# A change to a kernel

A Trainium2 kernel in raw Bass. Each change is traced through the code before it is run; then its result is given, and at the end why.

## The inputs

From the reference program:

~~~python
kernel_name = 'mk_flamingo_gated_d1_seqx_r4_3b7e6b'
~~~

The reference program's inputs, by name, type and shape:

~~~text
x: float32 [32, 112, 256]
ctx_1024: float32 [32, 375, 256]
g_xattn: float32 [1]
g_ffn: float32 [1]
L0_xattn_Wq: float32 [256, 256]
L0_xattn_bq: float32 [256]
L0_xattn_Wk: float32 [256, 256]
L0_xattn_bk: float32 [256]
L0_xattn_Wv: float32 [256, 256]
L0_xattn_bv: float32 [256]
L0_xattn_Wo: float32 [256, 256]
L0_xattn_bo: float32 [256]
L0_ffn_w_router: float32 [8, 256]
L0_ffn_w1: float32 [8, 256, 352]
L0_ffn_w2: float32 [8, 352, 256]
L0_ffn_w3: float32 [8, 256, 352]
~~~

## The kernel

This version passes the check below. Parts that the changes do not touch are left out, as marked.

~~~python
import concourse.bass as bass
from concourse import mybir
from concourse.alu_op_type import AluOpType as ALU
from contextlib import ExitStack
def flamingo(nc, x, ctx_kv, g_xattn, g_ffn, Wq, bq, Wk, bk, Wv, bv, Wo, bo, w_router, w1, w2, w3, out):
    f32, f32r, i32, bf16 = mybir.dt.float32, mybir.dt.float32r, mybir.dt.int32, mybir.dt.bfloat16
    ACT, AX = mybir.ActivationFunctionType, mybir.AxisListType
    B, SQ, EMB = x.shape
    SK = ctx_kv.shape[2]
    HEADS, HD = 16, EMB // 16
    KC = 3
    KW = SK // KC
    P = 128
    DC = EMB // P
    PAIRS = HEADS // 2
    SKP = SK + 1
    QW = 2 * SQ
    KQ = SKP + QW
    LN_EPS = 1e-5
    ONE_ROW = 96
    NSLOT = 3
    NX = 16
    GB = 4
    NG = B // GB
    NE, _, F = w1.shape
    TOK = B * SQ
    TOP = 2
    FC = (F + P - 1) // P
    TILES = TOP * TOK // P + NE - 1
    PER_E = TOK // P
    ROWS = (NE * PER_E + NE) * P
    TW = 64
    NS = 3
    NXG, NY = 6, 4
    NI = 10
    xn_dram = nc.dram_tensor("xn_scratch", (TOK + P, EMB), f32, kind="Internal").ap()
    table = nc.dram_tensor("slot_table", (ROWS, 2), i32, kind="Internal").ap()
    ctx = ExitStack()
    late = ExitStack()
    with ctx, late:
        def sb(name, shape, dt=f32):
            return ctx.enter_context(nc.sbuf_tensor(name, shape, dt))
        def sem(name):
            return ctx.enter_context(nc.semaphore(name))
        ident = sb("ident", [P, P])
        head_rows, q_mask = sb("head_rows", [P, 8]), sb("q_mask", [P, 2])
        wq_sb, wk_sb, wv_sb, wo_sb = (sb(n, [P, DC, EMB]) for n in ("wq_sb", "wk_sb", "wv_sb", "wo_sb"))
        bq_sb, bk_sb = sb("bq_sb", [P, DC]), sb("bk_sb", [P, DC])
        bv_col, bo_sb = sb("bv_col", [P, DC]), sb("bo_sb", [SQ, EMB])
        gates_in, tanh_g = sb("gates_in", [SQ, 2]), sb("tanh_g", [SQ, 2])
        bo_gated = sb("bo_gated", [SQ, EMB])
        wr_sb, wr_t = sb("wr_sb", [NE, EMB]), sb("wr_t", [P, DC, NE])
# ... lines 53 to 60 left out
        KLO, QHI, KHI, QLO = 0, SKP, KQ, KQ + SKP
        v_sb = sb("v_sb", [KW, NSLOT, KC, HEADS, 32])
# ... lines 63 to 73 left out
        both = sb("both", [SQ, GB, NE], bf16)
# ... lines 75 to 81 left out
        before, ones = sb("before", [SQ, SQ], bf16), sb("ones", [SQ, SQ], bf16)
# ... lines 83 to 91 left out
        split = late.enter_context(nc.sbuf_tensor("split", [P, 2, DC, 2 * KQ], f32r))
        stack = late.enter_context(nc.sbuf_tensor("stack", [ONE_ROW + 1, NSLOT, PAIRS, KQ], f32r))
# ... lines 94 to 99 left out
        ps = ctx.enter_context(nc.psum_tensor("ps", [P, 8, 512], f32))
        MAXB, EXPB, PVB, BA, BB_, BC = 0, 2, 4, 5, 6, 7
        XTB, AB, BB, HTB, YB = 0, 1, 2, 3, 4
        s_ident, s_heads, s_rows = sem("s_ident"), sem("s_heads"), sem("s_rows")
        s_wk, s_wq, s_wv, s_wo, s_bo, s_gate, s_wr = (sem(n) for n in ("s_wk", "s_wq", "s_wv", "s_wo", "s_bo", "s_gate", "s_wr"))
        s_x = [sem(f"s_xload{n}") for n in range(4)]
# ... lines 106 to 112 left out
        s_split0, s_one, s_vpad = sem("s_split0"), sem("s_one"), sem("s_vpad")
# ... lines 114 to 116 left out
        s_q_ps, s_q_raw, s_qhi, s_qlo = (sem(n) for n in ("s_q_ps", "s_q_raw", "s_qhi", "s_qlo"))
# ... lines 118 to 139 left out
        FIRST, LAST = -3, B
        LG, RK = 384, 400
        UNITS = [list(range(n, n + GB)) for n in range(0, B - GB, GB)] + [[B - 4, B - 3, B - 2], [B - 1]]
        NU = len(UNITS)
        def placed_before(u):
            return TOP * sum(len(UNITS[n]) for n in range(u % 2, u, 2))
        def wait(eng, s, v):
            if v > 0:
                eng.wait_ge(s, v)
        def live(n):
            return n if 0 <= n < B else None
        def xrow(n):
            return xa[:, n % NX, :]
        def bc_e(ap):
            return ap.rearrange("p (b o) -> p b o", o=1).broadcast_to([SQ, GB, NE])
        def bc_b(ap):
            return ap.rearrange("p (o e) -> p o e", o=1).broadcast_to([SQ, GB, NE])
        block = ctx.enter_context(nc.Block())
        @block.sync
        def _(sp):
            def load_ctx(b):
                wait(sp, s_v_ps, KC * (b - NSLOT + 1))
                sp.dma_start(ctx_t[:, b % NSLOT, :, :], ctx_kv[b, :, :].rearrange("(c p) s -> p c s", p=P)).then_inc(s_ctx[b % NSLOT], 16)
            def load_x(g):
                if g >= 4:
                    wait(sp, s_xn2, GB * (g - 3))
                    for n in range(GB):
                        wait(sp, s_x2st[n], 16 * (g - 3))
                sp.dma_start(xa[:, GB * g % NX:GB * g % NX + GB, :], x[GB * g:GB * g + GB, :, :].rearrange("b q d -> q b d")).then_inc(s_x[g % 4], 16)
            load_ctx(0)
            sp.dma_start(wk_sb[:, :, :], Wk.rearrange("(k p) n -> p k n", p=P)).then_inc(s_wk, 16)
            sp.dma_start(wq_sb[:, :, :], Wq.rearrange("(k p) n -> p k n", p=P)).then_inc(s_wq, 16)
            sp.dma_start(bk_sb[:, :], bk.rearrange("(k p) -> p k", p=P), allow_slow_non_contiguous=True).then_inc(s_wk, 16)
            sp.dma_start(bq_sb[:, :], bq.rearrange("(k p) -> p k", p=P), allow_slow_non_contiguous=True).then_inc(s_wq, 16)
            sp.dma_start(wv_sb[:, :, :], Wv.rearrange("(k p) n -> p k n", p=P)).then_inc(s_wv, 16)
            load_ctx(1)
            load_ctx(2)
            def store_x2(b):
                wait(sp, s_st2, b + 1)
                sp.dma_start(out[SQ * b:SQ * b + SQ, :], xrow(b)).then_inc(s_x2st[b % GB], 16)
            def store_xn2(r):
                sp.wait_ge(s_xn2 if r < B - 1 else s_xn2_end, min(r + 1, B - 1) if r < B - 1 else 1)
                sp.dma_start(xn_dram[SQ * r:SQ * r + SQ, :], xn2[:, r % GB, :]).then_inc(s_xn2st[r % GB], 16)
            for i in range(FIRST, LAST + 1):
                s, a = live(i + 2), live(i + 3)
                if s is not None:
                    if s < 2:
                        sp.wait_ge(s_split0, 1)
                    wait(sp, s_exp_ps, 12 * (s - NSLOT + 1))
                    wait(sp, s_klo, DC * (s + 1))
                    sp.sem_inc(s_met_sp, 1)
                    wait(sp, s_qlo, s + 1)
                    src, dst = split[:, s % 2, :, :].bitcast(f32), stack[:, s % NSLOT, :, :].bitcast(f32)
                    for g in range(2 if s == 0 else 4):
                        rows, pr = slice(32 * g, 32 * g + 32), slice(DC * g, DC * g + DC)
                        sp.dma_start(dst[0:32, pr, 0:SKP], src[rows, :, KHI:KHI + SKP]).then_inc(s_stack[s % NSLOT], 16)
                        sp.dma_start(dst[0:32, pr, SKP:KQ], src[rows, :, QHI:QHI + QW]).then_inc(s_stack[s % NSLOT], 16)
                        sp.dma_start(dst[32:64, pr, :], src[rows, :, KLO:KLO + KQ]).then_inc(s_stack[s % NSLOT], 16)
                        sp.dma_start(dst[64:96, pr, :], src[rows, :, KHI:KHI + KQ]).then_inc(s_stack[s % NSLOT], 16)
# ... lines 199 to 232 left out
            def load_idx(t):
                at = sp.value_load(s_idx[0:1, t:t + 1], min_val=0, max_val=ROWS // P - 1)
                if t >= NI:
                    sp.wait_ge(s_y, t - NI + 1)
                sp.dma_start(idx[:, t % NI, :], table.rearrange("(t p) c -> t p c", p=P)[bass.ds(at, 1), :, :].rearrange("t p c -> p (t c)")
                             ).then_inc(s_idx_in[t % NI], 16)
# ... lines 239 to 246 left out
        def _(gp):
# ... lines 248 to 252 left out
            gp.wait_ge(s_heads, 1)
            gp.affine_select(out=head_rows[:, :], in_=head_rows[:, :], compare_op=ALU.is_ge, fill=0.0, base=0,
                             pattern=[[-HD, 8]], channel_multiplier=1).then_inc(s_heads, 1)
            gp.wait_ge(s_heads, 2)
            gp.affine_select(out=head_rows[:, :], in_=head_rows[:, :], compare_op=ALU.is_ge, fill=0.0, base=HD - 1,
                             pattern=[[HD, 8]], channel_multiplier=-1).then_inc(s_heads, 1)
            for m in (KLO, KHI):
                last = gp.memset(split[:, :, :, m + SK:m + SKP].bitcast(f32), 0.0)
            last.then_inc(s_split0, 1)
            gp.wait_ge(s_msk, 1)
            def nm_rows(c, half):
                wait(gp, s_nm_t, 2 * c + half + 1)
                wait(gp, s_exp_ps, 12 * (c - NSLOT + 1))
                gp.sem_inc(s_met_gp, 1)
                dst = stack[ONE_ROW:ONE_ROW + 1, c % NSLOT, 4 * half:4 * half + 4, :].bitcast(f32)
                for h in range(2):
                    gp.dma_start(dst[:, :, SKP + SQ * h:SKP + SQ * h + SQ],
                                 negmax_t[4 * h:4 * h + 4, half, :].bitcast(f32)).then_inc(s_nmrow[half][c % NSLOT], 16)
            def place(u, j, k):
                gp.wait_ge(s_slots, u + 1)
                gp.sem_inc(s_met_gp, 1)
                gp.indirect_dma_start(table, bass.IndirectOffsetOnAxis(ap=slots_i[:, u % 2, GB * k + j:GB * k + j + 1], axis=0),
                                      pay[:, UNITS[u][j], k, :], None).then_inc(s_scat[u % 2], 16)
            def step(i):
                b, c, a = live(i), live(i + 1), live(i + 3)
                r = i - 2 if 0 <= i - 2 < B - 1 else None
                u, j = ((i - 8) // GB, (i - 8) % GB) if 8 <= i < B else (None, None)
                if b is not None:
                    nm_rows(b, 1)
                if r is not None:
                    gp.wait_ge(s_rstd2, r + 1)
                    wait(gp, s_xn2_ps, r - GB + 1)
                    gp.sem_inc(s_met_gp, 1)
                    wait(gp, s_xn2st[r % GB], 16 * (r // GB))
                    gp.tensor_scalar(xn2[:, r % GB, :], xrow(r), mv2[:, r % 2, 0:1], rstd2[:, r % 2:r % 2 + 1], ALU.subtract, ALU.mult).then_inc(s_xn2, 1)
                if c is not None:
                    gp.wait_ge(s_xn, c + 1)
                    if c == 0:
                        gp.wait_ge(s_bog, 1)
                    gp.tensor_tensor(xrow(c), xrow(c), bo_gated[:, :], ALU.add).then_inc(s_xb, 1)
                if u is not None:
                    gp.wait_ge(s_pv, 4 * b + 1)
                    if i == 8:
                        gp.wait_ge(s_tab0, 16)
                    place(u, j, 0)
                if c is not None:
                    nm_rows(c, 0)
                if a is not None:
                    gp.wait_ge(s_q_raw, a + 1)
                    wait(gp, s_qlo, a)
                    if a >= 2:
                        gp.sem_inc(s_met_gp, 1)
                        gp.wait_ge(s_stack[(a - 2) % NSLOT], 256 * ((a - 2) // NSLOT + 1))
                    for h in range(2):
                        mask = q_mask[:, h:h + 1].broadcast_to([P, DC * SQ]).rearrange("p (k q) -> p k q", k=DC)
                        gp.tensor_tensor(q_msk[:, :, h, :], q_raw[:, :, :], mask, ALU.mult)
                        last = gp.tensor_tensor(split[:, a % 2, :, QHI + SQ * h:QHI + SQ * h + SQ], q_raw[:, :, :], mask, ALU.mult)
                    last.then_inc(s_qhi, 1)
                    gp.wait_ge(s_qhi, a + 1)
                    gp.tensor_tensor(split[:, a % 2, :, QLO:QLO + QW], q_msk[:, :, :, :].rearrange("p k h q -> p k (h q)"),
                                     split[:, a % 2, :, QHI:QHI + QW].bitcast(f32), ALU.subtract).then_inc(s_qlo, 1)
                if u is not None:
                    gp.wait_ge(s_pv, 4 * b + 3)
                    place(u, j, 1)
                if -3 <= i < 0:
                    gp.wait_ge(s_qlo, i + 4)
                    gp.memset(stack[ONE_ROW:ONE_ROW + 1, i + 3, :, 0:SKP].bitcast(f32), 1.0).then_inc(s_one, 1)
                    gp.wait_ge(s_one, i + 4)
                if i == -2:
                    gp.memset(v_sb[:, :, :, :, HD:HD + 1], 1.0)
                    gp.memset(v_sb[:, :, :, :, HD + 1:32], 0.0).then_inc(s_vpad, 1)
                if i == 0:
                    gp.iota(pad_tab[:, :, :, :], pattern=[[0, 2], [1, P], [0, 2]], base=TOK, channel_multiplier=0).then_inc(s_pad, 1)
                    gp.wait_ge(s_pad, 1)
                    gp.memset(pad_tab[:, :, :, 1:2].bitcast(f32), 0.0).then_inc(s_pad, 1)
                    gp.iota(pay[:, :, :, :], pattern=[[SQ, B], [0, TOP], [0, 2]], base=0, channel_multiplier=1).then_inc(s_pay0, 1)
                if i == 1:
                    gp.iota(iota_i[:, :], pattern=[[1, P]], base=0, channel_multiplier=0).then_inc(s_iota, 1)
                    gp.memset(ones[:, :], 1.0).then_inc(s_shape, 1)
                    gp.memset(before[:, :], 1.0).then_inc(s_shape, 1)
                    gp.wait_ge(s_shape, 2)
                    gp.affine_select(out=before[:, :], in_=before[:, :], compare_op=ALU.is_gt, fill=0.0, base=0,
                                     pattern=[[1, SQ]], channel_multiplier=-1).then_inc(s_shape, 1)
            for i in range(FIRST, LAST + 1):
                step(i)
            for u in range(NU - 3, NU):
# ... lines 339 to 348 left out
            def gather(t):
                gp.wait_ge(s_idx_in[t % NI], 16 * (t // NI + 1))
                wait(gp, s_xg_ps, t - NXG + 1)
                gp.sem_inc(s_met_gp, 1)
                gp.indirect_dma_start(xg[:, t % NXG, :], None, xn_dram, bass.IndirectOffsetOnAxis(ap=idx[:, t % NI, 0:1], axis=0)
                                      ).then_inc(s_xg[t % NXG], 16)
            def add(t):
                if t > 0:
                    done = gp.value_load(w_idx[0:1, t:t + 1], min_val=1, max_val=TILES)
                    gp.wait_ge(s_done, done)
                gp.wait_ge(s_y, t + 1)
                gp.sem_inc(s_met_gp, 1)
                gp.indirect_dma_start(out, bass.IndirectOffsetOnAxis(ap=idx[:, t % NI, 0:1], axis=0), y[:, t % NY, :], None,
                                      compute_op=ALU.add).then_inc(s_add[t % NI], 16)
            AHEAD = 4
# ... lines 364 to 369 left out
        def _(act):
            def load_x(g):
                act.dma_start(xa[:, GB * g:GB * g + GB, :], x[GB * g:GB * g + GB, :, :].rearrange("b q d -> q b d")).then_inc(s_x[g], 16)
            def load_out_weights(g):
                for m in range(2):
                    act.dma_start(wo_sb[64 * g + 32 * m:64 * g + 32 * m + 32, :, :],
                                  Wo.rearrange("(m k g r) n -> m g r k n", m=2, k=2, g=2)[m, g, :, :, :]).then_inc(s_wo, 16)
                    act.dma_start(bv_col[64 * g + 32 * m:64 * g + 32 * m + 32, :],
                                  bv.rearrange("(m k g r) -> m g r k", m=2, k=2, g=2)[m, g, :, :], allow_slow_non_contiguous=True).then_inc(s_bv, 16)
            act.dma_start(gates_in[:, 0:1], g_xattn.rearrange("(a b) -> a b", a=1).broadcast_to([SQ, 1])).then_inc(s_gate, 16)
            act.dma_start(gates_in[:, 1:2], g_ffn.rearrange("(a b) -> a b", a=1).broadcast_to([SQ, 1])).then_inc(s_gate, 16)
            load_x(0)
            act.wait_ge(s_gate, 32)
            act.activation(tanh_g[:, :], gates_in[:, :], ACT.Tanh).then_inc(s_tanh, 1)
            act.preload_act_table_set("natural_log_exp_and_others")
            def root1(g):
                act.wait_ge(s_half1, g + 1)
                act.activation(lnv1[:, :], half1[:, :], ACT.Ln, scale=-2.0).then_inc(s_ln1, 1)
                act.wait_ge(s_ln1, g + 1)
                act.activation(lnr1[:, :], lnv1[:, :], ACT.Exp, scale=-0.5).then_inc(s_rs1, 1)
            def root2(r):
                act.wait_ge(s_half2, r + 1)
                act.activation(lnv2[:, :], half2[:, :], ACT.Ln, scale=-2.0).then_inc(s_ln2, 1)
                act.wait_ge(s_ln2, r + 1)
                act.activation(lnr2[:, :], lnv2[:, :], ACT.Exp, scale=-0.5).then_inc(s_rs2, 1)
            def route_exp(u):
                act.wait_ge(s_shift, u + 1)
                act.activation(r_exp[:, :], r_exp[:, :], ACT.Exp).then_inc(s_rexp, 1)
            def value_out(s, ch, bank):
                act.wait_ge(s_v_ps, KC * s + ch + 1)
                if ch == 0:
                    wait(act, s_pv, 4 * (s - NSLOT + 1))
                act.activation(v_sb[:, s % NSLOT, ch, :, 0:HD], ps[0:KW, bank, 0:EMB].rearrange("p (h d) -> p h d", d=HD), ACT.Copy).then_inc(s_v, 1)
            root1(0)
            load_x(1)
            act.dma_start(bo_sb[:, :], bo.rearrange("(a b) -> a b", a=1).broadcast_to([SQ, EMB])).then_inc(s_bo, 16)
            act.dma_start(wr_sb[:, :], w_router).then_inc(s_wr, 16)
            def step(i):
                e, b, c, s, a = (live(i + n) for n in (-1, 0, 1, 2, 3))
                r = i - 2 if 0 <= i - 2 < B - 1 else None
                for k in range(12):
                    if b is not None:
                        g, ch = k // 3, k % 3
                        act.wait_ge(s_exp_ps, 12 * b + k + 1)
                        if ch == 0:
                            wait(act, s_pv, 4 * b + g - 1)
                        act.activation(probs[:, g % 2, ch, :], ps[0:KW, EXPB + k % 2, 0:4 * SQ], ACT.Exp).then_inc(s_exp, 1)
                    if k == 0 and c is not None:
                        value_out(c, 2, BC)
                    if k == 0 and r is not None:
                        root2(r)
                    if k == 0 and i % GB == 0 and 1 <= i // GB + 1 < NG:
                        root1(i // GB + 1)
                    if k == 1 and s is not None:
                        value_out(s, 0, BA)
                    if k == 2 and b is not None:
                        if a is not None:
                            act.wait_ge(s_xn_ps, a + 1)
                        negmax_out(b, 1, BB_)
                    if k == 2 and e is not None:
                        act.wait_ge(s_pv, 4 * e + 4)
                        wait(act, s_ot_ps, e)
                        act.activation(pv_t[:, :, :], ps[:, PVB, 0:4 * SQ], ACT.Copy).then_inc(s_pv_t, 1)
                    if k == 3 and a is not None:
                        act.wait_ge(s_xn_ps, a + 1)
                        wait(act, s_q_ps, a)
                        act.activation(xn_t[:, :, :], ps[:, BB_, P:P + DC * SQ], ACT.Copy).then_inc(s_xn_t, 1)
                    if k in (4, 9) and a is not None:
                        m = k // 9
                        act.wait_ge(s_k_ps, DC * a + m + 1)
                        if a >= 2:
                            act.wait_ge(s_stack[(a - 2) % NSLOT], 256 * ((a - 2) // NSLOT + 1))
                        act.activation(split[:, a % 2, m, KHI:KHI + SK], ps[:, BB_ if m else BC, 0:SK], ACT.Identity, bias=bk_sb[:, m:m + 1]).then_inc(s_khi, 1)
                    if k == 6 and c is not None:
                        negmax_out(c, 0, BA)
                    if k == 6 and a is not None:
                        act.wait_ge(s_q_ps, a + 1)
                        wait(act, s_qhi, a)
                        for m in range(DC):
                            last = act.activation(q_raw[:, m, :], ps[:, BB_, SQ * m:SQ * m + SQ], ACT.Identity, bias=bq_sb[:, m:m + 1])
                        last.then_inc(s_q_raw, 1)
                    if k == 7 and s is not None:
                        value_out(s, 1, BC)
                    if k == 8 and e is not None:
                        act.wait_ge(s_on_ps, e + 1)
                        wait(act, s_o_ps, e)
                        act.activation(o_t[:, :, :], ps[:, BA, 0:DC * SQ], ACT.Copy).then_inc(s_o_t, 1)
                    if k == 10 and r is not None:
                        act.wait_ge(s_xn2_ps, r + 1)
                        wait(act, s_lg_ps, r - GB + 1)
                        act.activation(xn2_t[:, r % GB, :, :], ps[:, BC, 0:DC * SQ], ACT.Copy).then_inc(s_xn2_t, 1)
                    if k == 10 and i >= 6 and (i - 6) % GB == 0 and (i - 6) // GB < NU - 2:
                        route_exp((i - 6) // GB)
            def negmax_out(c, half, bank):
                act.wait_ge(s_nm_ps, 2 * c + half + 1)
                if c > 0:
                    act.wait_ge(s_nmrow[half][(c - 1) % NSLOT], 32 * ((c - 1) // NSLOT + 1))
                act.activation(negmax_t[:, half, :], ps[0:8, bank, 0:SQ], ACT.Copy).then_inc(s_nm_t, 1)
            def stack_first(groups):
                act.wait_ge(s_split0, 1)
                act.wait_ge(s_klo, DC)
                act.wait_ge(s_qlo, 1)
                src, dst = split[:, 0, :, :].bitcast(f32), stack[:, 0, :, :].bitcast(f32)
                for g in groups:
                    rows, pr = slice(32 * g, 32 * g + 32), slice(DC * g, DC * g + DC)
                    act.dma_start(dst[0:32, pr, 0:SKP], src[rows, :, KHI:KHI + SKP]).then_inc(s_stack[0], 16)
                    act.dma_start(dst[0:32, pr, SKP:KQ], src[rows, :, QHI:QHI + QW]).then_inc(s_stack[0], 16)
                    act.dma_start(dst[32:64, pr, :], src[rows, :, KLO:KLO + KQ]).then_inc(s_stack[0], 16)
                    act.dma_start(dst[64:96, pr, :], src[rows, :, KHI:KHI + KQ]).then_inc(s_stack[0], 16)
            for i in range(FIRST, LAST + 1):
                step(i)
                if i == -3:
                    load_out_weights(0)
                    load_out_weights(1)
                    stack_first((2, 3))
                if i == -2:
                    act.wait_ge(s_wr_ps, 1)
                    act.activation(wr_t[:, :, :], ps[:, 0, 0:DC * NE], ACT.Copy).then_inc(s_wr_t, 1)
            r = B - 1
            root2(r)
            act.wait_ge(s_xn2_ps, r + 1)
            act.wait_ge(s_lg_ps, r - GB + 1)
            act.activation(xn2_t[:, r % GB, :, :], ps[:, BC, 0:DC * SQ], ACT.Copy).then_inc(s_xn2_t, 1)
# ... lines 493 to 508 left out
        def _(dve):
            chain = [0]
            def link(ins):
                chain[0] += 1
                ins.then_inc(s_link, 1)
                dve.wait_ge(s_link, chain[0])
            def halve1(g):
                dve.tensor_scalar(half1[:, :], mv1[:, g % 2, :, 1], LN_EPS, -0.5, ALU.add, ALU.mult).then_inc(s_half1, 1)
            def polish1(g):
                dve.wait_ge(s_rs1, g + 1)
                link(dve.tensor_tensor(lnt1[:, :], lnr1[:, :], lnr1[:, :], ALU.mult))
                link(dve.tensor_tensor(lnt1[:, :], lnt1[:, :], half1[:, :], ALU.mult))
                dve.scalar_tensor_tensor(out=rstd1[:, g % 2, :], in0=lnt1[:, :], scalar=1.5, in1=lnr1[:, :], op0=ALU.add,
                                         op1=ALU.mult).then_inc(s_rstd1, 1)
                dve.wait_ge(s_rstd1, g + 1)
            def polish2(r):
                dve.wait_ge(s_rs2, r + 1)
                link(dve.tensor_tensor(lnt2[:, :], lnr2[:, :], lnr2[:, :], ALU.mult))
                link(dve.tensor_tensor(lnt2[:, :], lnt2[:, :], half2[:, :], ALU.mult))
                dve.scalar_tensor_tensor(out=rstd2[:, r % 2:r % 2 + 1], in0=lnt2[:, :], scalar=1.5, in1=lnr2[:, :], op0=ALU.add,
                                         op1=ALU.mult).then_inc(s_rstd2, 1)
            def route(u, part):
                n = len(UNITS[u])
                first, nn = UNITS[u][0], n * NE
                lgu, eq, lg2 = lg[:, u % 2, 0:n, :], r_eq[:, 0:n, :], r_lg2[:, 0:n, :]
                top, top2, col, inv = r_max[:, 0:n], r_max2[:, 0:n], r_col[:, 0:n], r_inv[:, 0:n]
                bothu = both[:, 0:n, :]
                expu, exp2 = r_exp[:, 0:nn].rearrange("p (b e) -> p b e", e=NE), r_exp[:, GB * NE:GB * NE + n]
                def over_e(ap):
                    return ap.rearrange("p (b o) -> p b o", o=1).broadcast_to([SQ, n, NE])
                def over_b(ap):
                    return ap.rearrange("p (o e) -> p o e", o=1).broadcast_to([SQ, n, NE])
                if part == 0:
                    link(dve.tensor_reduce(top, lgu, axis=AX.X, op=ALU.max))
                    link(dve.tensor_tensor(eq, lgu, over_e(top), ALU.is_equal))
                    link(dve.tensor_tensor(eq, eq, over_b(first_e[:, :]), ALU.mult))
                    link(dve.tensor_reduce(col, eq, axis=AX.X, op=ALU.max))
                    link(dve.tensor_tensor(r_mask[:, 0, 0:n, :], eq, over_e(col), ALU.is_equal))
                    link(dve.scalar_tensor_tensor(out=lg2, in0=r_mask[:, 0, 0:n, :], scalar=-1e30, in1=lgu, op0=ALU.mult, op1=ALU.add))
                if part == 1:
                    link(dve.tensor_reduce(top2, lg2, axis=AX.X, op=ALU.max))
                    link(dve.tensor_tensor(eq, lg2, over_e(top2), ALU.is_equal))
                    link(dve.tensor_tensor(eq, eq, over_b(first_e[:, :]), ALU.mult))
                    link(dve.tensor_reduce(col, eq, axis=AX.X, op=ALU.max))
                    link(dve.tensor_tensor(r_mask[:, 1, 0:n, :], eq, over_e(col), ALU.is_equal))
                    wait(dve, s_rank, u)
                    dve.tensor_tensor(bothu, r_mask[:, 0, 0:n, :], r_mask[:, 1, 0:n, :], ALU.add).then_inc(s_both, 1)
                if part == 2:
                    wait(dve, s_rexp, u)
                    dve.tensor_tensor(expu, lgu, over_e(top), ALU.subtract)
                    dve.tensor_tensor(exp2, top2, top, ALU.subtract).then_inc(s_shift, 1)
                    dve.wait_ge(s_both, u + 1)
                    link(dve.tensor_reduce(r_new[:, :], bothu.rearrange("p b e -> p e b"), axis=AX.X, op=ALU.add))
                    if u == 0:
                        dve.tensor_copy(cum[:, 0, :], r_new[:, :]).then_inc(s_cum, 1)
                    else:
                        dve.wait_ge(s_cum, u)
                        dve.tensor_tensor(cum[:, u % 2, :], cum[:, (u - 1) % 2, :], r_new[:, :], ALU.add).then_inc(s_cum, 1)
                if part == 3:
                    dve.wait_ge(s_rank, u + 1)
                    bank = BB_ if u < NU - 2 else (BA if u == NU - 2 else BC)
                    dve.tensor_tensor(r_slot[:, 0:n, :], ps[0:SQ, bank, RK:RK + nn].rearrange("p (b e) -> p b e", e=NE), over_b(e_cap[:, :]),
                                      ALU.add).then_inc(s_slot, 1)
                if part == 4:
                    dve.wait_ge(s_rexp, u + 1)
                    if u == 0:
                        dve.wait_ge(s_pay0, 1)
                    link(dve.tensor_reduce(inv, expu, axis=AX.X, op=ALU.add))
                    link(dve.reciprocal(inv, inv))
                    gate = pay[:, first:first + n, :, 1].bitcast(f32)
                    link(dve.tensor_scalar(gate[:, :, 0], inv, tanh_g[:, 1:2], None, ALU.mult))
                    link(dve.scalar_tensor_tensor(out=gate[:, :, 1], in0=exp2, scalar=tanh_g[:, 1:2], in1=inv, op0=ALU.mult, op1=ALU.mult))
                if part == 5:
                    dve.wait_ge(s_slot, u + 1)
                    for k in range(TOP):
                        last = dve.tensor_tensor(r_pick[:, k, 0:n, :], r_mask[:, k, 0:n, :], r_slot[:, 0:n, :], ALU.mult)
                    link(last)
                    picked = slots[:, :].rearrange("p (k b) -> p k b", k=TOP)[:, :, 0:n]
                    link(dve.tensor_reduce(picked, r_pick[:, :, 0:n, :], axis=AX.X, op=ALU.add))
                    wait(dve, s_scat[u % 2], 16 * placed_before(u))
                    dve.tensor_copy(slots_i[:, u % 2, :].rearrange("p (k b) -> p k b", k=TOP)[:, :, 0:n], picked).then_inc(s_slots, 1)
            dve.wait_ge(s_heads, 3)
            link(dve.tensor_reduce(q_mask[:, :], head_rows[:, :].rearrange("p (g h) -> p h g", h=2), axis=AX.X, op=ALU.add))
            dve.tensor_scalar(q_mask[:, :], q_mask[:, :], float(HD) ** -0.5, None, ALU.mult).then_inc(s_msk, 1)
            dve.wait_ge(s_x[0], 16)
            for n in range(GB):
                last = dve.bn_stats(st1[:, n, :], xrow(n))
# ... lines 596 to 601 left out
            def step(i):
# ... lines 603 to 606 left out
                for k in range(12):
# ... lines 608 to 611 left out
                    if k == 4 and e is not None:
                        dve.wait_ge(s_ot_ps, e + 1)
                        heads = ps[0:SQ, BA, :].rearrange("p (h c) -> p h c", c=32)
                        dve.reciprocal(rsum[:, :], heads[:, :, HD]).then_inc(s_rsum, 1)
                        dve.wait_ge(s_rsum, e + 1)
                        wait(dve, s_on_ps, e)
                        dve.tensor_tensor(o_nat[:, :].rearrange("p (h d) -> p h d", d=HD), heads[:, :, 0:HD],
                                          rsum[:, :].rearrange("p (h o) -> p h o", o=1).broadcast_to([SQ, HEADS, HD]), ALU.mult).then_inc(s_o_nat, 1)
                    if k == 10 and e is not None:
                        dve.wait_ge(s_o_ps, e + 1)
# ... lines 622 to 630 left out
                    if k % 3 != 2 and c is not None:
# ... lines 632 to 634 left out
                        if p4 == 0:
                            wait(dve, s_nm_ps, 2 * c + half - 1)
                        dve.tensor_reduce(negmax[:, half, :, p4], ps[0:SQ, MAXB:MAXB + 2, 0:SK], axis=AX.X, op=ALU.max, negate=True).then_inc(s_max, 1)
                    if k == 10 and e is not None:
                        dve.wait_ge(s_x2, e + 1)
# ... lines 640 to 644 left out
                    if k == 8 and i % GB in (2, 3):
                        g = (i + 6) // GB if i % GB == 2 else (i + 5) // GB
                        if 1 <= g < NG:
                            first = 0 if i % GB == 2 else 2
                            dve.wait_ge(s_x[g % 4], 16 * (g // 4 + 1))
                            for n in (first, first + 1):
                                last = dve.bn_stats(st1[:, n, :], xrow(GB * g + n))
# ... lines 652 to 664 left out
                        dve.tensor_copy(lg[:, r // GB % 2, r % GB, :], ps[0:SQ, BB_, LG:LG + NE]).then_inc(s_lg, 1)
                    if routed is not None and k in (2, 5, 8):
                        if k == 2:
                            dve.wait_ge(s_lg, GB * routed + GB)
                        route(routed, (2, 5, 8).index(k))
                    if routed is not None and k == 11:
                        route(routed, 3)
                    if settled is not None and k in (2, 5):
                        route(settled, 4 if k == 2 else 5)
                if i == -3:
                    dve.wait_ge(s_tanh, 1)
                    dve.wait_ge(s_bo, 16)
                    link(dve.tensor_scalar(bo_gated[:, :], bo_sb[:, :], tanh_g[:, 0:1], None, ALU.mult))
                    dve.wait_ge(s_bv, 64)
                    for n in range(DC):
                        last = dve.tensor_scalar(o_t[:, n, :], head_rows[:, 0:1].broadcast_to([P, SQ]), 0.0, bv_col[:, n:n + 1], ALU.mult, ALU.add)
                    last.then_inc(s_bvb, 1)
                if i == -2:
                    dve.wait_ge(s_bo_ps, 1)
                    dve.scalar_tensor_tensor(out=bo_gated[:, :], in0=ps[0:SQ, BA, 0:EMB], scalar=tanh_g[:, 0:1], in1=bo_gated[:, :],
                                             op0=ALU.mult, op1=ALU.add).then_inc(s_bog, 1)
                if i == 2:
                    dve.wait_ge(s_iota, 1)
                    link(dve.tensor_copy(iota_c[:, :], iota_i[:, :]))
                    dve.tensor_scalar(first_e[:, :], iota_c[0:SQ, 0:NE], -1.0, float(NE), ALU.mult, ALU.add)
                    dve.tensor_scalar(e_cap[:, :], iota_c[0:SQ, 0:NE], float(PER_E * P), None, ALU.mult)
                    link(dve.tensor_scalar(thresh[:, :], iota_c[0:1, 0:PER_E], float(P), None, ALU.mult))
            for i in range(FIRST, LAST + 1):
                step(i)
            r = B - 1
# ... lines 695 to 707 left out
            dve.wait_ge(s_tot, 1)
            counts = ps[0:1, BB_, 0:NE].rearrange("p (e o) -> p e o", o=1).broadcast_to([1, NE, PER_E])
            link(dve.tensor_tensor(n_cmp[:, :, :], counts, thresh[:, :].rearrange("p (o n) -> p o n", o=1).broadcast_to([1, NE, PER_E]), ALU.is_gt))
            link(dve.tensor_reduce(n_tiles[:, :], n_cmp[:, :, :], axis=AX.X, op=ALU.add))
            link(dve.tensor_scalar(n_tiles[:, :], n_tiles[:, :], 1.0, None, ALU.max))
# ... lines 713 to 719 left out
            def over_e(ap):
                return ap.rearrange("p (o e) -> p o e", o=1).broadcast_to([1, TW, NE])
# ... lines 722 to 736 left out
            for t in range(TILES + 1):
# ... lines 738 to 742 left out
                if t > 0:
                    dve.wait_ge(s_y_ps, t)
                    dve.wait_ge(s_idx_in[(t - 1) % NI], 16 * ((t - 1) // NI + 1))
                    if t - 1 >= NY:
                        dve.wait_ge(s_done, t - NY)
                    dve.tensor_scalar(y[:, (t - 1) % NY, :], ps[:, YB, 0:EMB], idx[:, (t - 1) % NI, 1:2].bitcast(f32), None, ALU.mult).then_inc(s_y, 1)
        @block.tensor
        def _(pe):
            pe.wait_ge(s_ident, 2)
            def exps(b, k):
                g, ch = k // 3, k % 3
                if k == 0 and b < NSLOT:
                    pe.wait_ge(s_one, b + 1)
                if k % 6 == 0:
                    pe.wait_ge(s_nmrow[k // 6][b % NSLOT], 32 * (b // NSLOT + 1))
                wait(pe, s_exp, 12 * b + k - 1)
                for m in range(2):
                    p = 2 * g + m
                    last = pe.matmul(ps[0:KW, EXPB + k % 2, QW * m:QW * m + QW],
                                     stack[:, b % NSLOT, p, KW * ch:KW * ch + KW], stack[:, b % NSLOT, p, SKP:KQ], start=True, stop=True)
                last.then_inc(s_exp_ps, 1)
            def values(b, g):
                pe.wait_ge(s_exp, 12 * b + 3 * g + 3)
                if g == 0:
                    if b == 0:
                        pe.wait_ge(s_vpad, 1)
                    pe.wait_ge(s_v, KC * (b + 1))
                    wait(pe, s_pv_t, b)
# ... lines 771 to 776 left out
            def maxes(c, t):
                if t == 0:
                    pe.wait_ge(s_stack[c % NSLOT], 256 * (c // NSLOT + 1))
                wait(pe, s_max, 8 * c + t)
                for h in range(2):
                    last = pe.matmul(ps[0:SQ, MAXB + h, 0:SKP], stack[0:ONE_ROW, c % NSLOT, t, SKP + SQ * h:SKP + SQ * h + SQ],
                                     stack[0:ONE_ROW, c % NSLOT, t, 0:SKP], start=True, stop=True)
                last.then_inc(s_max_ps, 1)
            def value_proj(s, ch, bank):
                for n in range(DC):
                    last = pe.matmul(ps[0:KW, bank, 0:EMB], ctx_t[:, s % NSLOT, n, KW * ch:KW * ch + KW], wv_sb[:, n, :], start=(n == 0), stop=(n == DC - 1))
                last.then_inc(s_v_ps, 1)
            def key_proj(a, m, bank):
                for n in range(DC):
                    last = pe.matmul(ps[:, bank, 0:SK], wk_sb[:, n, P * m:P * m + P], ctx_t[:, a % NSLOT, n, :], start=(n == 0), stop=(n == DC - 1))
                last.then_inc(s_k_ps, 1)
            def negmax_turn(c, half, bank):
                pe.wait_ge(s_max, 8 * c + 4 * half + 4)
                pe.transpose(ps[0:8, bank, 0:SQ], negmax[:, half, :, :].rearrange("p a b -> p (a b)"), ident[0:SQ, 0:SQ]).then_inc(s_nm_ps, 1)
            def turn2(r, bank):
                for m in range(DC):
                    last = pe.transpose(ps[:, bank, SQ * m:SQ * m + SQ], xn2[:, r % GB, P * m:P * m + P], ident[0:SQ, 0:SQ])
                last.then_inc(s_xn2_ps, 1)
            def logits(r, bank, col):
                pe.wait_ge(s_xn2_t, r + 1)
                for m in range(DC):
                    last = pe.matmul(ps[0:SQ, bank, col:col + NE], xn2_t[:, r % GB, m, :], wr_t[:, m, :], start=(m == 0), stop=(m == DC - 1))
                last.then_inc(s_lg_ps, 1)
# ... lines 805 to 820 left out
            def step(i):
                e, b, c, s, a = (live(i + n) for n in (-1, 0, 1, 2, 3))
                r = i - 2 if 0 <= i - 2 < B - 1 else None
                routed = (i - 6) // GB if i >= 6 and (i - 6) % GB == 0 and (i - 6) // GB < NU - 2 else None
                for k in range(12):
                    if b is not None:
# ... lines 827 to 833 left out
                    if k == 0 and s is not None:
                        if i == -2:
                            pe.wait_ge(s_wv, 16)
                        elif i == -1:
                            pe.wait_ge(s_bog, 1)
                        elif i <= 1:
                            pe.wait_ge(s_nm_t, 2 * i + 1)
                        else:
                            pe.wait_ge(s_x2, i - 1)
                        value_proj(s, 0, BA)
                    if k == (3 if i == FIRST else 1) and (a is not None or b is not None):
                        if i >= 3:
                            pe.wait_ge(s_lg, i - 2)
                            if i >= 7 and (i - 7) % GB == 0 and (i - 7) // GB < NU - 2:
                                pe.wait_ge(s_slot, (i - 7) // GB + 1)
                        elif i >= -2:
                            pe.wait_ge(s_klo, 2 * (i + 3))
                        if b is not None:
                            negmax_turn(b, 1, BB_)
                        if a is not None:
                            pe.wait_ge(s_xn, a + 1)
                            for m in range(DC):
                                last = pe.transpose(ps[:, BB_, P + SQ * m:P + SQ * m + SQ], xn[:, P * m:P * m + P], ident[0:SQ, 0:SQ])
                            last.then_inc(s_xn_ps, 1)
                    if k == 2 and a is not None:
                        if c is not None:
                            pe.wait_ge(s_v, KC * c + 3)
                        elif a == 1:
                            pe.wait_ge(s_klo, 1)
                        else:
                            pe.wait_ge(s_wk, 32)
                        pe.wait_ge(s_ctx[a % NSLOT], 16 * (a // NSLOT + 1))
                        key_proj(a, 0, BC)
                    if k == 3 and e is not None:
                        if s is not None:
                            pe.wait_ge(s_v, KC * s + 1)
                        else:
                            pe.wait_ge(s_x2, e)
                        pe.wait_ge(s_pv_t, e + 1)
# ... lines 873 to 875 left out
                    if k == 5 and a is not None:
                        if a == 0:
                            pe.wait_ge(s_wq, 32)
                        pe.wait_ge(s_xn_t, a + 1)
                        for m in range(DC):
                            for n in range(DC):
                                last = pe.matmul(ps[:, BB_, SQ * m:SQ * m + SQ], wq_sb[:, n, P * m:P * m + P], xn_t[:, n, :],
                                                 start=(n == 0), stop=(n == DC - 1))
                        last.then_inc(s_q_ps, 1)
                    if k == 5 and c is not None:
                        if e is not None:
                            pe.wait_ge(s_o_nat, e + 1)
                        else:
                            pe.wait_ge(s_v, KC * s + 1)
                        negmax_turn(c, 0, BA)
# ... lines 891 to 938 left out
                if i == -2:
                    pe.wait_ge(s_wr, 16)
                    for m in range(DC):
                        last = pe.transpose(ps[:, 0, NE * m:NE * m + NE], wr_sb[:, P * m:P * m + P], ident[0:NE, 0:NE])
# ... lines 943 to 963 left out
            pe.wait_ge(s_lg, B)
            pe.matmul(ps[0:1, BB_, 0:NE], ones[:, 0:1], cum[:, (NU - 1) % 2, :], start=True, stop=True).then_inc(s_tot, 1)
            pe.wait_ge(s_map, 1)
            pe.wait_ge(s_w13, 208)
            pe.wait_ge(s_hpad, 1)
            def inner(t, w, bank, e, s):
                for k in range(DC):
                    last = pe.matmul(ps[:, bank, 0:F], xg_t[:, t % NS, k, :], w[k][:, bass.ds(e, 1), :].rearrange("p e f -> p (e f)"),
                                     start=(k == 0), stop=(k == DC - 1))
                last.then_inc(s, 1)
# ... lines 974 to 1007 left out
_INS = ['x', 'ctx_1024', 'g_xattn', 'g_ffn', 'L0_xattn_Wq', 'L0_xattn_bq', 'L0_xattn_Wk', 'L0_xattn_bk', 'L0_xattn_Wv',
        'L0_xattn_bv', 'L0_xattn_Wo', 'L0_xattn_bo', 'L0_ffn_w_router', 'L0_ffn_w1', 'L0_ffn_w2', 'L0_ffn_w3']
def kernel(**inputs):
# ... lines 1011 to 1015 left out
    for name in _INS:
# ... lines 1017 to 1021 left out
        args.append(nc.dram_tensor(f"in_{name}_dram", a.shape, mybir.dt.from_np(a.dtype), kind="ExternalInput").ap())
    b, q, d = inputs['x'].shape
    args.append(nc.dram_tensor("out_0_dram", (b * q + 128, d), mybir.dt.float32, kind="ExternalOutput").ap())
# ... lines 1025 to 1028 left out
~~~

## The check

Each version is built for the chip and then run in the instruction-level simulator with its race detector on. The run must end, and the outputs must be finite and agree with the reference within bounds. A version can fail by a data race, a semaphore race, a deadlock, NaN or inf, wrong values, a read of memory that it has not written, or a refusal by the build. The simulator fills memory that was never written with NaN and refuses most reads of bytes that still belong to an earlier tile.

## Change 1, to the kernel above

~~~diff
--- before.py
+++ after.py
@@ -166,11 +166,12 @@
                     for n in range(GB):
                         wait(sp, s_x2st[n], 16 * (g - 3))
                 sp.dma_start(xa[:, GB * g % NX:GB * g % NX + GB, :], x[GB * g:GB * g + GB, :, :].rearrange("b q d -> q b d")).then_inc(s_x[g % 4], 16)
+            load_x(0)
+            sp.dma_start(wq_sb[:, :, :], Wq.rearrange("(k p) n -> p k n", p=P)).then_inc(s_wq, 16)
             load_ctx(0)
             sp.dma_start(wk_sb[:, :, :], Wk.rearrange("(k p) n -> p k n", p=P)).then_inc(s_wk, 16)
-            sp.dma_start(wq_sb[:, :, :], Wq.rearrange("(k p) n -> p k n", p=P)).then_inc(s_wq, 16)
+            sp.dma_start(bq_sb[:, :], bq.rearrange("(k p) -> p k", p=P), allow_slow_non_contiguous=True).then_inc(s_wq, 16)
             sp.dma_start(bk_sb[:, :], bk.rearrange("(k p) -> p k", p=P), allow_slow_non_contiguous=True).then_inc(s_wk, 16)
-            sp.dma_start(bq_sb[:, :], bq.rearrange("(k p) -> p k", p=P), allow_slow_non_contiguous=True).then_inc(s_wq, 16)
             sp.dma_start(wv_sb[:, :, :], Wv.rearrange("(k p) n -> p k n", p=P)).then_inc(s_wv, 16)
             load_ctx(1)
             load_ctx(2)
@@ -259,6 +260,13 @@
             for m in (KLO, KHI):
                 last = gp.memset(split[:, :, :, m + SK:m + SKP].bitcast(f32), 0.0)
             last.then_inc(s_split0, 1)
+            gp.wait_ge(s_split0, 1)
+            for n in range(NSLOT):
+                gp.memset(stack[ONE_ROW:ONE_ROW + 1, n, :, 0:SKP].bitcast(f32), 1.0).then_inc(s_one, 1)
+            gp.wait_ge(s_one, NSLOT)
+            gp.memset(v_sb[:, :, :, :, HD:HD + 1], 1.0)
+            gp.memset(v_sb[:, :, :, :, HD + 1:32], 0.0).then_inc(s_vpad, 1)
+            gp.wait_ge(s_vpad, 1)
             gp.wait_ge(s_msk, 1)
             def nm_rows(c, half):
                 wait(gp, s_nm_t, 2 * c + half + 1)
@@ -314,13 +322,6 @@
                 if u is not None:
                     gp.wait_ge(s_pv, 4 * b + 3)
                     place(u, j, 1)
-                if -3 <= i < 0:
-                    gp.wait_ge(s_qlo, i + 4)
-                    gp.memset(stack[ONE_ROW:ONE_ROW + 1, i + 3, :, 0:SKP].bitcast(f32), 1.0).then_inc(s_one, 1)
-                    gp.wait_ge(s_one, i + 4)
-                if i == -2:
-                    gp.memset(v_sb[:, :, :, :, HD:HD + 1], 1.0)
-                    gp.memset(v_sb[:, :, :, :, HD + 1:32], 0.0).then_inc(s_vpad, 1)
                 if i == 0:
                     gp.iota(pad_tab[:, :, :, :], pattern=[[0, 2], [1, P], [0, 2]], base=TOK, channel_multiplier=0).then_inc(s_pad, 1)
                     gp.wait_ge(s_pad, 1)
@@ -378,7 +379,6 @@
                                   bv.rearrange("(m k g r) -> m g r k", m=2, k=2, g=2)[m, g, :, :], allow_slow_non_contiguous=True).then_inc(s_bv, 16)
             act.dma_start(gates_in[:, 0:1], g_xattn.rearrange("(a b) -> a b", a=1).broadcast_to([SQ, 1])).then_inc(s_gate, 16)
             act.dma_start(gates_in[:, 1:2], g_ffn.rearrange("(a b) -> a b", a=1).broadcast_to([SQ, 1])).then_inc(s_gate, 16)
-            load_x(0)
             act.wait_ge(s_gate, 32)
             act.activation(tanh_g[:, :], gates_in[:, :], ACT.Tanh).then_inc(s_tanh, 1)
             act.preload_act_table_set("natural_log_exp_and_others")
@@ -400,10 +400,10 @@
                 if ch == 0:
                     wait(act, s_pv, 4 * (s - NSLOT + 1))
                 act.activation(v_sb[:, s % NSLOT, ch, :, 0:HD], ps[0:KW, bank, 0:EMB].rearrange("p (h d) -> p h d", d=HD), ACT.Copy).then_inc(s_v, 1)
+            act.wait_ge(s_x[0], 16)
+            load_out_weights(0)
             root1(0)
             load_x(1)
-            act.dma_start(bo_sb[:, :], bo.rearrange("(a b) -> a b", a=1).broadcast_to([SQ, EMB])).then_inc(s_bo, 16)
-            act.dma_start(wr_sb[:, :], w_router).then_inc(s_wr, 16)
             def step(i):
                 e, b, c, s, a = (live(i + n) for n in (-1, 0, 1, 2, 3))
                 r = i - 2 if 0 <= i - 2 < B - 1 else None
@@ -434,7 +434,7 @@
                         act.wait_ge(s_xn_ps, a + 1)
                         wait(act, s_q_ps, a)
                         act.activation(xn_t[:, :, :], ps[:, BB_, P:P + DC * SQ], ACT.Copy).then_inc(s_xn_t, 1)
-                    if k in (4, 9) and a is not None:
+                    if k in ((7, 9) if i == FIRST else (4, 9)) and a is not None:
                         m = k // 9
                         act.wait_ge(s_k_ps, DC * a + m + 1)
                         if a >= 2:
@@ -448,6 +448,10 @@
                         for m in range(DC):
                             last = act.activation(q_raw[:, m, :], ps[:, BB_, SQ * m:SQ * m + SQ], ACT.Identity, bias=bq_sb[:, m:m + 1])
                         last.then_inc(s_q_raw, 1)
+                        if i == FIRST:
+                            load_out_weights(1)
+                            act.dma_start(bo_sb[:, :], bo.rearrange("(a b) -> a b", a=1).broadcast_to([SQ, EMB])).then_inc(s_bo, 16)
+                            act.dma_start(wr_sb[:, :], w_router).then_inc(s_wr, 16)
                     if k == 7 and s is not None:
                         value_out(s, 1, BC)
                     if k == 8 and e is not None:
@@ -479,8 +483,6 @@
             for i in range(FIRST, LAST + 1):
                 step(i)
                 if i == -3:
-                    load_out_weights(0)
-                    load_out_weights(1)
                     stack_first((2, 3))
                 if i == -2:
                     act.wait_ge(s_wr_ps, 1)
@@ -671,7 +673,7 @@
                         route(routed, 3)
                     if settled is not None and k in (2, 5):
                         route(settled, 4 if k == 2 else 5)
-                if i == -3:
+                if i == -2:
                     dve.wait_ge(s_tanh, 1)
                     dve.wait_ge(s_bo, 16)
                     link(dve.tensor_scalar(bo_gated[:, :], bo_sb[:, :], tanh_g[:, 0:1], None, ALU.mult))
@@ -679,7 +681,6 @@
                     for n in range(DC):
                         last = dve.tensor_scalar(o_t[:, n, :], head_rows[:, 0:1].broadcast_to([P, SQ]), 0.0, bv_col[:, n:n + 1], ALU.mult, ALU.add)
                     last.then_inc(s_bvb, 1)
-                if i == -2:
                     dve.wait_ge(s_bo_ps, 1)
                     dve.scalar_tensor_tensor(out=bo_gated[:, :], in0=ps[0:SQ, BA, 0:EMB], scalar=tanh_g[:, 0:1], in1=bo_gated[:, :],
                                              op0=ALU.mult, op1=ALU.add).then_inc(s_bog, 1)
@@ -841,7 +842,7 @@
                         else:
                             pe.wait_ge(s_x2, i - 1)
                         value_proj(s, 0, BA)
-                    if k == (3 if i == FIRST else 1) and (a is not None or b is not None):
+                    if k == 1 and (a is not None or b is not None):
                         if i >= 3:
                             pe.wait_ge(s_lg, i - 2)
                             if i >= 7 and (i - 7) % GB == 0 and (i - 7) // GB < NU - 2:
@@ -855,7 +856,7 @@
                             for m in range(DC):
                                 last = pe.transpose(ps[:, BB_, P + SQ * m:P + SQ * m + SQ], xn[:, P * m:P * m + P], ident[0:SQ, 0:SQ])
                             last.then_inc(s_xn_ps, 1)
-                    if k == 2 and a is not None:
+                    if k == (6 if i == FIRST else 2) and a is not None:
                         if c is not None:
                             pe.wait_ge(s_v, KC * c + 3)
                         elif a == 1:
~~~

### Trace

1. The hunks in the diff's order.
- SP prologue: `load_x(0)` (xa slots 0..3, `s_x[0]`) and Wq go first, and bq is placed before bk (`s_wq`, `s_wk`).
- Pool prologue: the ones in stack row 96 (`s_one`) and the v_sb padding (`s_vpad`) are written up front, with waits on `s_split0`, `s_one` and `s_vpad`.
- Pool step: the same writes are removed, together with `gp.wait_ge(s_qlo, i + 4)` and `gp.wait_ge(s_one, i + 4)`.
- ACT prologue: `load_x(0)` goes away. A wait on `s_x[0]` and `load_out_weights(0)` come in. The bo_sb and wr_sb loads leave.
- ACT step: for i = -3 the first KHI write moves from k = 4 to k = 7. `load_out_weights(1)`, bo_sb and wr_sb are issued after q_raw.
- ACT loop: the two old out-weight loads go.
- DVE: the bo_gated, o_t and `s_bvb` block moves from the end of i = -3 to the end of i = -2, ahead of the `s_bo_ps` wait.
- PE: at i = -3 the xn transposes move from k = 3 to k = 1, and `key_proj(0, 0, BC)` moves from k = 2 to k = 6.

2. SP counts. `s_wq` gets 16 from Wq and 16 from bq, and PE waits 32. `s_wk` gets 32 and PE waits 32. Both are full totals, so landing order among the DMAs does not matter. `s_x[0]` gets 16 from one DMA, since ACT's copy of that load is removed. `load_x(0)` takes neither branch of `if g >= 4`, and `load_ctx(0)` waits on nothing. The next increment of `s_x[0]` is group 4's, held behind `s_xn2` at 4. Its producers need ACT work that follows ACT's new wait, so that wait of 16 cannot be met by a different DMA.

3. Ones in stack. Slots written were i+3 = 0, 1, 2, and now n = 0, 1, 2: the same bytes, row 96, columns 0:SKP. Other writers of row 96 are the `nm_rows` DMAs, at columns SKP and up. The stack DMAs write rows 0..95. No bytes are shared.
Could PE's `pe.wait_ge(s_one, b + 1)` pass for the wrong slot? The three memsets run in order on one queue. Pool also waits `s_one` at 3 before any q work, so `s_qlo` = 1 follows all three. The slot 0 stack copies wait on `s_qlo` = 1, and maxes(0) waits 256 on `s_stack[0]`. The feed to exps(0) therefore comes after all the memsets.

4. Removed Pool waits: `s_qlo` at 1, 2, 3 and `s_one` at 1, 2, 3. What else did the `s_qlo` waits protect? The next trip overwrites q_msk, which the previous QLO subtraction reads. That trip retains `wait(gp, s_qlo, a)`: at i = -2, a = 1 waits 1; at i = -1, a = 2 waits 2; at i = 0, a = 3 waits 3. Thus q_msk is still ordered. The split buffer alternates by a % 2, and for a >= 2 `s_stack[(a - 2) % NSLOT]` at `256 * ((a - 2) // NSLOT + 1)` guards its reuse.

5. v_sb padding. Columns HD and HD+1:32 are written, while ACT's `value_out` writes 0:HD, so the writes are disjoint. values(0, 0) waits `s_vpad` at 1. Pool now also waits for it itself before continuing, which only adds order. The later `gp.wait_ge(s_msk, 1)` depends on `s_heads` at 3, already issued above the new memsets; no cycle arises there.

6. ACT DMAs. `load_out_weights(0)` and `(1)` together give `s_wo` 64 and `s_bv` 64. DVE's `s_bv` wait is 64, so the total is unchanged. bo_sb and wr_sb are loaded inside the i = -3, k = 6 block, where a = 0, so the branch is taken exactly once. Their consumers are DVE's `dve.wait_ge(s_bo, 16)`, now at i = -2, and PE's `pe.wait_ge(s_wr, 16)` at the end of i = -2. Names and extents match the removed lines. In ACT's prologue, `s_x[0]` comes from SP without any dependence on ACT, and root1(0) needs only DVE's statistics of x.

7. First trip, i = -3, with e, b, c, s None and a = 0.
- PE k = 1: no entry wait applies (i >= 3 and i >= -2 are false); it waits `s_xn` 1, transposes into BB_ from column P, `s_xn_ps` = 1.
- ACT k = 3: copies to xn_t, `s_xn_t` = 1.
- PE k = 5: waits `s_wq` 32 and `s_xn_t` 1, writes q into BB_ from column 0 after ACT has drained that bank, `s_q_ps` = 1.
- PE k = 6: takes the else branch, `s_wk` 32, plus `s_ctx[0]` 16; key_proj into BC, `s_k_ps` = 1.
- ACT k = 6: q_raw from BB_, `s_q_raw` = 1, then the DMAs.
- ACT k = 7: m = 7 // 9 = 0, waits `s_k_ps` 1, reads BC. ACT k = 9: m = 1, waits `s_k_ps` 2, reads BB_.
The conditional tuple gives each m once, and BC and BB_ are not reused wrongly by these printed lines.

8. Can DVE block that reordered trip by producing klo(0) before xn(0)? The DVE lines are partly left out. The earlier order settles it: klo(0) needed KHI(0) at ACT k = 4, behind xn_t at k = 3, hence behind PE's transposes and `s_xn` 1. DVE therefore already had to issue xn(0) before its klo(0). Moving the key work later preserves that direction.

9. The second key projection at i = -3 is in PE lines left out after the k = 5 block. It writes BB_, so it belongs after q_raw drains. At k = 6 or later it follows `key_proj(0, 0, BC)` textually, since that block is printed above; then `s_k_ps` counts m = 0 first. Its exact k cannot be read.

10. Second trip, i = -2. PE k = 1 waits `s_klo` 2, so both banks of the first keys are drained before new transposes go to BB_. PE k = 2, a = 1, waits `s_klo` 1. The special k = 6 no longer applies. Later trips match their earlier order, the last included: i = B has a None, so neither moved PE block runs for a.

11. The DVE move: does PE wait for `s_bvb` before DVE can reach it? The PE lines producing `s_bo_ps` are left out. `value_proj(0, 0, BA)` at i = -2, k = 0 waits only `s_wv`, while DVE reads the bias from BA after its step(-2), as before. A bias matmul at the end of i = -3 would have been overwritten in the passing version. It must therefore come within i = -2, after that value bank is drained, and before `pe.wait_ge(s_bog, 1)` at i = -1.
If it sits in the tail beside the `s_wr` transposes, DVE's step(-2) needs only PE work already issued: DVE finishes, raises `s_bvb`, PE answers `s_bo_ps`, DVE raises `s_bog`. If it sat in the middle of the k loop ahead of key work DVE needs, both would stop. The printed tail at i = -2 favours the first, without proving it.

12. Values in the moved DVE block: `s_tanh`, `s_bo` 16 and `s_bv` 64 precede the reads; o_t is rewritten by ACT only when e exists, from i = 1. Pool's `s_bog` wait at c = 0 is i = -1, after the block. `link` counts stay in program order.

13. Weighing: no printed access loses its order, and every total still matches. The riskiest new access is PE's early reordering of BB_ and BC at i = -3, closed by `pe.wait_ge(s_xn_t, a + 1)` and ACT's `s_k_ps` waits. The remaining risk is a deadlock over the unseen `s_bvb` wait, which the bank BA argument makes unlikely. The version is expected to pass.

Verdict before the run: it passes the check (chance of passing: 80 in 100).

### Result

The version passed the check. It also gave the right result on a Trainium2 chip.

## Why change 1 passed

A near version failed with a data race:

~~~text
RaceCondition: Serialization hazard (Pool instruction with Q7 core 6 writing SBUF partitions 96-111 then Pool instruction with Q7 core 0 writing SBUF partitions 96-111): the earlier instruction is Pool instruction #12 and engine Pool is only synchronized with Pool instructions through #9 when the current instruction issues; two Q7 cores both reading, or both writing, the same 16 SBUF partitions at the same time can corrupt data and hang the Pool engine (seen on trn2 hardware). Make the Pool engine wait for the earlier instruction's completion before it issues the current one.
Earlier instruction:
[cut]
~~~

From that version to this one:

~~~diff
--- before.py
+++ after.py
@@ -261,4 +261,5 @@
                 last = gp.memset(split[:, :, :, m + SK:m + SKP].bitcast(f32), 0.0)
             last.then_inc(s_split0, 1)
+            gp.wait_ge(s_split0, 1)
             for n in range(NSLOT):
                 gp.memset(stack[ONE_ROW:ONE_ROW + 1, n, :, 0:SKP].bitcast(f32), 1.0).then_inc(s_one, 1)
~~~

The delicate place is the Pool prologue. The `split` memsets start at partition 0 and cover 128 partitions, so Q7 core 6 writes 96-111. The `stack` memset starts at `ONE_ROW`, 96, so core 0 writes there. Different buffers, same 16 partitions, different cores.

The rule comes from the message: two cores must not both read or both write the same 16 partitions at once. The Trainium skill's GPSIMD page adds why program order is not enough: a core begins its share of the next Pool instruction while others may still be writing. `gp.wait_ge(s_split0, 1)` waits for the last `split` memset to complete.

The near version lacks only that wait. Its message has core 6 writing 96-111, then core 0, with Pool synchronized only through #9 while the earlier instruction is #12. The pair is likely the last `split` memset and the first `stack` memset.

Before the change, `gp.wait_ge(s_qlo, i + 4)` stood before the `stack` memset. It waited on Pool's own subtraction, which starts at partition 0 and follows the `split` memsets on the same cores. In the other direction, `gp.wait_ge(s_one, NSLOT)` now precedes the `v_sb` memsets, as `gp.wait_ge(s_one, i + 4)` did.

The trace in hindsight. The forecast was right, but its reasons leave out the deciding risk. Step 1 lists the wait on `s_split0` and no later step tests it. Step 4 asks what the removed `s_qlo` waits protected and finds only `q_msk` and `split` reuse, not the ordering of core 6 and core 0 on partitions 96-111. Step 3 compares the writers of row 96 by their bytes only, and otherwise tests PE's wait on `s_one`, not the Q7 cores.



Step 9 rests on left-out lines for the second key projection, and step 11 guesses where the bias matmul sits. Step 8 rests partly on left-out DVE lines. The pass settles that these orders do not deadlock in the simulator, and the correct chip run agrees.

To carry over. When Pool writes are moved next to each other, compare each operand's start partition as well as its bytes: where starts 0 and 96 put different Q7 cores on the same 16 partitions, look for a Pool wait on the earlier instruction's completion. For each removed wait, ask also which neighbouring Pool instructions it separated.
